# A change to a kernel

A Trainium2 kernel in raw Bass. Each change is traced through the code before it is run; then its result is given, and at the end why.

## The inputs

The reference program's inputs, by name, type and shape:

~~~text
L0_attn_a_x: float32 [8, 1024, 256]
L0_attn_a_in_proj_w: float32 [1024, 256]
L0_attn_a_in_proj_b: float32 [1024]
L0_attn_a_conv_w: float32 [512, 1, 4]
L0_attn_a_conv_b: float32 [512]
L0_attn_a_x_proj_w: float32 [32, 512]
L0_attn_a_x_proj_b: float32 [32]
L0_attn_a_dt_proj_w: float32 [512, 512]
L0_attn_a_dt_proj_b: float32 [512]
L0_attn_a_A_log: float32 [512, 16]
L0_attn_a_D_param: float32 [512]
L0_attn_a_out_proj_w: float32 [256, 512]
L0_attn_a_out_proj_b: float32 [256]
L0_attn_a_norm_alpha: float32 [256]
L0_attn_a_norm_bias: float32 [256]
L0_attn_a_in_norm_alpha: float32 [256]
L0_attn_a_in_norm_bias: float32 [256]
L0_attn_b_Wq: float32 [256, 256]
L0_attn_b_bq: float32 [256]
L0_attn_b_Wk: float32 [256, 256]
L0_attn_b_bk: float32 [256]
L0_attn_b_Wv: float32 [256, 256]
L0_attn_b_bv: float32 [256]
L0_attn_b_Wo: float32 [256, 256]
L0_attn_b_bo: float32 [256]
L0_ffn_router_w: float32 [16, 256]
L0_ffn_router_b: float32 [16]
L0_ffn_expert_w: float32 [16, 256, 256]
~~~

## The kernel

This version passes the check below. Parts that the changes do not touch are left out, as marked.

~~~python
import math
from contextlib import ExitStack
import concourse.bass as bass
from concourse import mybir
NB, L, D = 8, 1024, 256
E, N, TAPS = 512, 16, 4
P = 128
NT = L // P
NTILES = NB * NT
KD, EB = D // P, E // P
CH = 16
NC = P // CH
SL = CH + 1
ST = EB * N
# ... lines 15 to 18 left out
RB = 32
X, TOPK = 16, 6
# ... lines 21 to 23 left out
AHEAD = 64
def build(nc, dram, out):
    f32, bf16 = mybir.dt.float32, mybir.dt.bfloat16
    ALU, ACT, AX = mybir.AluOpType, mybir.ActivationFunctionType, mybir.AxisListType
    ctx = ExitStack()
    with ctx:
        def sb(name, shape, dt=f32):
            return ctx.enter_context(nc.sbuf_tensor(name, shape, dt))
        def sig(name):
            return ctx.enter_context(nc.semaphore(name))
# ... lines 34 to 52 left out
        be_row = sb("be_row", [P, D])
# ... lines 54 to 62 left out
        zr = [sb(f"zr{k}", [P, ST, P]) for k in range(2)]
        hb = [sb(f"hb{k}", [P, ST, SL]) for k in range(2)]
# ... lines 65 to 68 left out
        x1b = [sb(f"x1b{k}", [P, D]) for k in range(2)]
        xn = sb("xn", [P, D])
# ... lines 71 to 73 left out
        yg = sg
# ... lines 75 to 82 left out
        u = [sb(f"u{k}", [P, EB, P]) for k in range(2)]
        bcv = sb("bcv", [RB, P])
        st = sb("st", [P, 4, 6])
        mv = sb("mv", [P, 4, 2])
        r1a = [sb(f"r1a{k}", [P, 1]) for k in range(2)]
        r1b = [sb(f"r1b{k}", [P, 1]) for k in range(2)]
# ... lines 89 to 96 stand in the diff
        mxn = sb("mxn", [P, D])
        mxT = [sb(f"mxT{k}", [P, KD, P]) for k in range(2)]
        macc = [sb(f"macc{k}", [P, D]) for k in range(2)]
        mst = sb("mst", [P, 6])
        mmv = sb("mmv", [P, 2])
        ms = sb("ms", [P, 16])
        lgt = sb("lgt", [P, X])
        mx8 = sb("mx8", [P, 8])
        ex = sb("ex", [P, X + 2])
# ... lines 106 to 109 left out
        bias = prod[:].rearrange("p a b c -> p (a b c)")[:, 0:3 * P + D + EB]
        left = prod[:].rearrange("p a b c -> p (a b c)")[:, 1024:1024 + 3 * P + D]
        big = [t[:].rearrange("p a b -> p (a b)") for t in zr]
        AW = KD * L
# ... lines 114 to 116 left out
        r1, r2 = (half_major(1, n) for n in range(2))
# ... lines 118 to 123 left out
        NG = L // TG
# ... lines 125 to 127 left out
        def x_rows(n):
            return rows_of((hb, sz + u)[n // NT % 2], n % NT)
        def x3_rows(n):
            return rows_of((bbc, cbc)[n // NT % 2], n % NT)
        F0, F1, YP, G0, G1 = (ctx.enter_context(nc.psum_tensor(f"ps{k}", [P, 512], f32)) for k in range(5))
        trio = ctx.enter_context(nc.psum_tensor("ps_dA", [P, 3 * 512], f32))
# ... lines 134 to 140 stand in the diff
        GM, YT = (G0,), G1
        G4 = (G0, G1, F0, F1)
        XP = 512 - P
        QUAD = (BC, YP, F0, F1)
        s_w2, s_win, s_heavy = sig("s_w2"), sig("s_win"), sig("s_heavy")
# ... lines 146 to 155 stand in the diff
        dve_x = ("st", "mv", "nmm", "lgb", "nm", "router", "ac")
        act_x = ("ln", "rs", "nmr", "xn", "xTs", "ex")
        pe_x = ("xT", "lg", "mm")
        sp_x = ("o_even", "o_odd")
        dve_a = ("st", "mv", "xn", "qk1", "qk2", "hm", "cv", "qs", "ks", "s1", "s2", "hn", "cw", "cs", "cc", "mx", "nm",
                 "rs", "rl", "v", "kvm", "og", "x2", "x3")
        act_a = ("ln", "rn", "xTs", "pjs", "l1", "r1", "l2", "r2", "sa", "e", "kvs")
# ... lines 163 to 166 left out
        M = {n: sig("m_" + n) for n in dve_m + act_m + pool_m + pe_m + sp_m}
        R = {n: sig("x_" + n) for n in dve_x + act_x + pe_x + sp_x}
        R["o"] = (R["o_even"], R["o_odd"])
        A["x"] = (A["x_even"], A["x_odd"])
        def head_start(eng, *groups):
            for d, names in groups:
                for n in names:
                    eng.sem_inc(d[n], AHEAD)
# ... lines 175 to 201 left out
        def late_pair(s):
            q = LATE.index(s)
            return (NTILES - 2, X // 2 - HELD + q) if q < HELD else (NTILES - 1, q - HELD)
        def in_time(i, p):
            return not (isinstance(i, int) and i == NTILES + 1 and p >= X // 2 - HELD)
        F2 = (F0, YP)
        def early_tile(i, c, back=0):
            if not isinstance(i, int) or i < NTILES:
                return None
            n = (i - NTILES - 1) * NC + c + EARLY - back
            return n if 0 <= n < NT else None
        def norm_bank(n):
            return (F2 if n < NT else (F0, F1))[n % 2]
        def routed(b, t):
            n = (b - 1) * NT + t + 1
# ... lines 217 to 222 stand in the diff
            half, at, w = t0 // HT, t0 % HT, s1 - s0
            return (prod[:].rearrange("p n t e -> p e n t")[:, :, :, at:at + w],
                    hb[c % 2][:].rearrange("p (e n) s -> p e n s", e=EB)[:, :, :, s0:s1],
                    cbc[half][:, :, at:at + w].rearrange("p (e n) s -> p e n s", e=1).broadcast_to([P, EB, N, w]))
        block = ctx.enter_context(nc.Block())
        x2d, bcd = dram["x2d"], dram["bcd"]
        @block.sync
        def _(sp):
# ... lines 231 to 233 left out
            sp.wait_ge(M["xn"], AHEAD)
            sp.dma_start(xt[0][:], flat_tile(dram["x"], 0)).then_inc(M["x"], 16)
            sp.dma_start(bias, dram["biases"]).then_inc(s_bias, 16)
# ... lines 237 to 241 left out
            def passed():
                sp.sem_inc(s_passed, 1)
            def spread_rows(k, w, h):
                return bcd[k, h, w].partition_broadcast(P)
            def step(i, k, stages):
                if "S" in stages:
                    sp.wait_ge(M["bt"], AHEAD + i * NC)
                    sp.dma_start(bbc[1][:], spread_rows(k, 0, 1)).then_inc(M["bb1"], 16)
                if "B" in stages:
                    sp.wait_ge(M["x1"], AHEAD + i - 1)
# ... lines 252 to 255 left out
                if "L" in stages:
                    sp.wait_ge(M["xn"], AHEAD + i + 3)
                    sp.dma_start(xt[0][:], flat_tile(dram["x"], i + 3)).then_inc(M["x"], 16)
                if "G" in stages:
                    sp.wait_ge(M["bcv"], AHEAD + i + 2)
                    sp.dma_start(bcd[1 - k].rearrange("h w n t -> (w n) h t"),
                                 bcv[:].rearrange("r (h t) -> r h t", h=2)).then_inc(M["bcd"], 16)
# ... lines 263 to 276 left out
            def first_batch():
# ... lines 278 to 281 left out
                sp.wait_ge(M["y"], AHEAD + NTILES * 4)
                sp.dma_start(w_a, dram["w_qkvo"]).then_inc(s_wa, 16)
                sp.wait_ge(M["o4"], AHEAD + NTILES)
# ... lines 285 to 288 left out
            for k in range(2):
                sp.wait_ge(R["o"][k], AHEAD + NTILES // 2 * 16)
            for b in range(NB + 1):
# ... lines 292 to 294 left out
                for n in range(max(b - 1, 0) * NT, b * NT):
                    sp.wait_ge(R["ac"], AHEAD + (n + NTILES + 1) * (X + 1))
                    sp.dma_start(flat_tile(out, n), macc[n % 2][:]).then_inc(R["o"][n % 2], 16)
            for k in range(2):
                sp.wait_ge(R["o"][k], AHEAD + NTILES * 16)
        @block.gpsimd
        def _(g):
            head_start(g, (M, pool_m))
            TT = nc.gpsimd.tensor_tensor
# ... lines 304 to 306 left out
            def product(i, k, c):
                g.wait_ge(M["scan"], AHEAD + i * NC + c + 1)
# ... lines 309 to 320 left out
            def last_product(i):
                g.wait_ge(M["hs"], AHEAD + i + 1)
                multiply(NC - 1, CH, SL).then_inc(M["prodp"], 1)
            def inputs(i, k, c):
# ... lines 325 to 327 left out
                g.wait_ge(M["sq"], AHEAD + i * NC + c - 1)
                g.wait_ge(M["st0"], AHEAD + i * NC + c - 1)
                t0, half = c * CH, c // HC
                TT(hb[c % 2][:].rearrange("p (e n) s -> p e n s", e=EB)[:, :, :, 1:SL],
                   u[k][:, :, t0:t0 + CH].rearrange("p e (n s) -> p e n s", n=1).broadcast_to([P, EB, N, CH]),
                   bbc[half][:, :, t0 - half * HT:t0 - half * HT + CH].rearrange("p (e n) s -> p e n s", e=1)
                   .broadcast_to([P, EB, N, CH]), ALU.mult).then_inc(M["bt"], 1)
            def extra(i, k, c, stages):
                if c == 1 and "G" in stages:
                    g.wait_ge(M["ldt"], AHEAD + i + 2)
                    g.wait_ge(M["xcv"], AHEAD + i + 2)
                    TT(u[1 - k][:], dt[:], xcv[1 - k][:], ALU.mult).then_inc(M["u"], 1)
                if c == 3 and "G" in stages:
                    g.wait_ge(M["ss"], AHEAD + i + 2)
                    g.wait_ge(M["yg"], AHEAD + (i if "B" in stages else 0))
                    TT(sz[1 - k][:], zt[:], sg[:], ALU.mult).then_inc(M["sz"], 1)
                if c == 5 and "F" in stages:
                    g.wait_ge(M["sx"], AHEAD + i + 3)
                    g.wait_ge(M["sk"], AHEAD + (i + 1 if "S" in stages else 0))
                    TT(xcv[k][:], xc[:], sg[:], ALU.mult).then_inc(M["xcv"], 1)
            def step(i, k, stages):
                for c in range(NC):
                    if "S" in stages:
                        product(i, k, c)
                    extra(i, k, c, stages)
                    if c == NC - 1 and "S" in stages:
                        last_product(i)
                    if c < NC - 2 and "S" in stages:
                        inputs(i, k, c + 2)
                    if c >= NC - 2 and "G" in stages:
                        inputs(i + 1, 1 - k, c + 2 - NC)
            g.wait_ge(s_w, 16 * len(resident))
            pipeline(g, step)
        @block.scalar
        def _(a):
            act = nc.scalar.activation
            nc.scalar.preload_act_table_set("natural_log_exp_and_others")
            head_start(a, (M, act_m), (R, act_x), (A, act_a))
            a.wait_ge(s_w, 16 * len(resident))
            a.wait_ge(s_setup, 1)
            act(aneg[:], aneg[:], ACT.Exp).then_inc(s_aexp, 1)
            a.wait_ge(s_setup, 2)
            def decays(i, k, lo, hi):
                if lo == 0:
                    a.wait_ge(M["ldt"], AHEAD + i + 1)
                    a.wait_ge(M["dA"], AHEAD + (i - 1) * NC)
                for s in range(lo, hi):
                    last = act(zr[k][:, s, :], dt[:, s // N, :], ACT.Relu, bias=10.0, scale=aneg[:, s:s + 1])
                if hi == ST:
                    last.then_inc(M["zr"], 1)
            def exponentials(i, k, c):
                if c == 0:
                    a.wait_ge(M["zr"], AHEAD + i + 1)
                a.wait_ge(M["scan"], AHEAD + i * NC + c)
                act(dA3[:, :, 1:SL], zr[k][:, :, c * CH:(c + 1) * CH], ACT.Exp, bias=-10.0).then_inc(M["dA"], 1)
            def squares(i, c):
# ... lines 384 to 398 stand in the diff
                act(yT[:], YT[:, half * D:(half + 1) * D], ACT.Copy).then_inc(M["yt"], 1)
# ... lines 400 to 412 stand in the diff
                a.wait_ge(R["xT"], AHEAD + n + 1)
                a.wait_ge(R["mm"], AHEAD + (n - 1) * 8)
                act(flat(mxT[k]), bank[:, 0:D], ACT.Copy).then_inc(R["xTs"], 1)
            def route_init(n, k, x, stored):
                a.wait_ge(R["router"], AHEAD + n * ROUTER + 8)
                stored()
                a.wait_ge(R["ac"], AHEAD + n * (X + 1))
                act(macc[k][:], x, ACT.Identity, bias=ms[:, 12:13]).then_inc(R["ac"], 1)
            def route_exp(n):
                a.wait_ge(R["nm"], AHEAD + n + 1)
                act(ex[:, 0:X], lgt[:], ACT.Exp, bias=ms[:, 2:3], accum_out=ms[:, 3:4]).then_inc(R["ex"], 1)
            table = ["ln"]
            def ln_exp():
                if table[0] != "ln":
                    nc.scalar.preload_act_table_set("natural_log_exp_and_others")
                table[0] = "ln"
# ... lines 429 to 431 left out
            def norm_scale(n):
                k = n % 2
                ln_exp()
                a.wait_ge(A["mv"], AHEAD + n + 1)
                act(sc[:, 2 * k:2 * k + 1], mv[:, k, 1:2], ACT.Ln, bias=1e-5).then_inc(A["ln"], 1)
                a.wait_ge(A["ln"], AHEAD + n + 1)
                act(sc[:, 2 * k + 1:2 * k + 2], sc[:, 2 * k:2 * k + 1], ACT.Exp, scale=-0.5).then_inc(A["rn"], 1)
# ... lines 439 to 443 left out
            def step(i, k, stages):
                L_, F, G_, S_, B, X_ = (n in stages for n in "LFGSBX")
                kept = None
                if k == 0:
                    kept = (NT // 2 - 1 if (i + 2) % NT == 0 else 0) if isinstance(i, int) else i // 2 % (NT // 2)
                for c in range(NC):
                    if early_tile(i, c) is not None:
                        norm_scale(early_tile(i, c))
                    if early_tile(i, c, 1) is not None:
                        norm_copy(early_tile(i, c, 1))
                    if c == 0 and F:
                        a.wait_ge(M["nx"], AHEAD + i + 3)
# ... lines 456 to 467 stand in the diff
                        exponentials(i, k, c + 1)
# ... lines 469 to 479 stand in the diff
                        for j in range(KD):
                            act(xnT[:, j, :], F0[:, j * P:(j + 1) * P], ACT.Identity, bias=be_in[:, j:j + 1],
                                scale=ga_in[:, j:j + 1]).then_inc(M["xnTs"], 1)
                    if c == 1:
                        if isinstance(i, int) and i == -2:
                            a.wait_ge(s_zero, 1)
                        if F:
                            a.wait_ge(M["conv"], AHEAD + i + 2)
                            history, ends = xin[:, :, 0:TAPS - 1], xin[:, :, P:]
                            if kept is None:
                                act(history, ends, ACT.Copy).then_inc(M["carry"], 1)
                            else:
                                act(history, ends, ACT.Identity, scale=carry[:, bass.ds(kept, 1)]).then_inc(M["carry"], 1)
                        if X_:
                            route_copy(i - 2, k, F1)
                    if c == 2 and G_:
                        a.wait_ge(M["zb"], AHEAD + i + 2)
                        a.wait_ge(M["xcv"], AHEAD + i + 2)
                        a.wait_ge(M["op"], AHEAD + (i if B else 0))
                        act(sg[:], zt[:], ACT.Exp, scale=-1.0).then_inc(M["ez"], 1)
                        a.wait_ge(M["ez"], AHEAD + i + 2)
                        act(sg[:], sg[:], ACT.Ln, bias=1.0).then_inc(M["lz"], 1)
                        a.wait_ge(M["lz"], AHEAD + i + 2)
                        act(sg[:], sg[:], ACT.Exp, scale=-1.0).then_inc(M["ss"], 1)
# ... lines 504 to 516 stand in the diff
                            act(dtt[:], dtt[:], ACT.Exp).then_inc(M["edt"], 1)
                            a.wait_ge(M["edt"], AHEAD + i + 3)
                            a.wait_ge(M["u"], AHEAD + (i + 2 if G_ else 0))
                            act(dt[:], dtt[:], ACT.Ln, bias=1.0).then_inc(M["ldt"], 1)
                        if X_ and in_time(i, X // 2 - 1):
                            route_init(i - 2, k, x1b[k][:], lambda: a.wait_ge(R["o"][k], AHEAD + (i - 2 - k) * 8))
                    if G_ and c < NC - 1:
# ... lines 524 to 526 left out
                    if c == 5 and S_:
                        copy_sums(i, 0)
                    if c == 4 and F:
                        a.wait_ge(M["xcc"], AHEAD + i + 3)
                        a.wait_ge(M["sz"], AHEAD + (i + 2 if G_ else 0))
                        act(sg[:], xc[:], ACT.Exp, scale=-1.0).then_inc(M["ex"], 1)
                        a.wait_ge(M["ex"], AHEAD + i + 3)
                        act(sg[:], sg[:], ACT.Ln, bias=1.0).then_inc(M["lx"], 1)
                        a.wait_ge(M["lx"], AHEAD + i + 3)
                        act(sg[:], sg[:], ACT.Exp, scale=-1.0).then_inc(M["sx"], 1)
            step(-3, 1, "L")
# ... lines 538 to 541 left out
            def log_of(b, m, dst, mmd, done, c0):
# ... lines 543 to 546 left out
                act(dst[:, j, g], QUAD[m][:], ACT.Ln, bias=ac[:, c0 + j:c0 + j + 1]).then_inc(A[done], 1)
            def reciprocal_of(b, m, dst, ready, done):
# ... lines 549 to 551 left out
                act(dst[:, j, g], dst[:, j, g], ACT.Exp, scale=-1.0).then_inc(A[done], 1)
            def attend(b, s):
                if s < 12:
                    w, (j, g) = s // 4, group(s % 4)
                    a.wait_ge(A["pj"], AHEAD + b * 12 + s + 1)
                    o, bias = (qa, ka, va)[w][:, j, g], b_qkv[:, w, j:j + 1]
                    if w < 2:
                        sigmoid(o, QUAD[s % 4][:], bias=bias, accum_out=ac[:, s:s + 1]).then_inc(A["pjs"], 1)
                    else:
                        act(o, QUAD[s % 4][:], ACT.Identity, bias=bias).then_inc(A["pjs"], 1)
# ... lines 562 to 573 left out
                if s == 31:
                    for j in range(KD):
                        a.wait_ge(A["nm"], AHEAD + b + 1)
                        ln_exp()
                        act(xTa[:, j, :], xTa[:, j, :], ACT.Exp, bias=ac[:, 42 + j:43 + j], accum_out=ac[:, 44 + j:45 + j])\
                            .then_inc(A["e"], 1)
                if s in (33, 34):
                    for m in (0, 1) if s == 33 else (2, 3):
# ... lines 582 to 584 left out
                        sigmoid(r2[:, j, g], QUAD[m][:], bias=ac[:, 36 + j:37 + j]).then_inc(A["sa"], 1)
# ... lines 586 to 593 left out
            def slot(b, t, p):
                n, s = routed(b, t), t * (X // 2) + p
                if b < NB and s == 56:
                    attend(b, s)
                if n is not None:
                    r, k, x = n + NTILES, n % 2, x3_rows(n)
# ... lines 600 to 606 stand in the diff
                        ln_exp()
                        route_exp(r)
                if b < NB and s != 56:
                    attend(b, s)
                if b == 0 and t * (X // 2) + p == LATE[HELD - 1]:
                    route_init(NTILES - 1, 1, x1b[1][:], lambda: a.wait_ge(R["o"][1], AHEAD + (NTILES - 2) * 8))
                if n is not None and p == 7:
# ... lines 614 to 616 left out
        def _(pe):
# ... lines 618 to 620 left out
            def sum_states(i, h):
                products_done(pe, i, QUARTER_ENDS[h])
                if h % 2 == 0:
                    pe.wait_ge(M["yt"], AHEAD + i * 2 + h // 2)
# ... lines 625 to 628 left out
            def sums_back(i, half):
                pe.wait_ge(M["yt"], AHEAD + i * 2 + half + 1)
# ... lines 631 to 634 left out
            def route(n, k, bank):
                pe.wait_ge(R["xn"], AHEAD + n + 1)
# ... lines 637 to 663 left out
            def transposes(n):
                pe.wait_ge(A["xn"], AHEAD + n + 1)
# ... lines 666 to 669 left out
            def step(i, k, stages):
                F, S_, B, X_, Y = (n in stages for n in "FSBXY")
# ... lines 672 to 706 left out
                            pe.wait_ge(M["bcv"], AHEAD + min_tiles(i + 2, stages))
# ... lines 708 to 844 left out
            def slot(b, t, p):
                n = (b - 1) * NT + t
                if b == 0 and t * (X // 2) + p in LATE:
                    m, q = late_pair(t * (X // 2) + p)
                    if t * (X // 2) + p == LATE[0]:
                        pe.wait_ge(R["ac"], AHEAD + m * (X + 1) + 2 * q + 1)
                        pe.wait_ge(M["yt"], AHEAD + NTILES * 2)
# ... lines 852 to 864 left out
        def _(v):
            V = nc.vector
            TT, TS, STT = V.tensor_tensor, V.tensor_scalar, V.scalar_tensor_tensor
            head_start(v, (M, dve_m), (R, dve_x), (A, dve_a))
            V.memset(c_eps6[:], 1e-6)
            V.memset(ones[:], 1.0)
            V.memset(ex[:, X:X + 2], -1.0)
            V.memset(dA3[:, :, 0:1], 0.0).then_inc(s_setup, 1)
            v.wait_ge(s_w, 16 * len(resident))
            v.wait_ge(s_aexp, 1)
            TS(aneg[:], aneg[:], -1.0, None, ALU.mult).then_inc(s_setup, 1)
            def settle():
                v.sem_inc(s_settle, 1)
# ... lines 878 to 881 left out
            def scan(i, k, c):
                q = i * NC + c
                cur = hb[c % 2]
                v.wait_ge(M["dA"], AHEAD + q + 1)
                v.wait_ge(M["bt"], AHEAD + q + 1)
                v.wait_ge(M["st0"], AHEAD + q)
                states = cur[:].rearrange("p a b -> p (a b)")
                V.tensor_tensor_scan(states, dA, states, 0.0, ALU.mult,
                                     ALU.add).then_inc(M["scan"], 1)
            def reduce(i, c):
# ... lines 892 to 898 stand in the diff
                v.wait_ge(M["ne"], AHEAD + q + 1)
                products_done(v, i, c - 1)
                last = cur[:, :, CH:SL].rearrange("p (e n) s -> p e (n s)", e=EB)
                factor = nf.rearrange("p (e t) -> p e t", t=1).broadcast_to([P, EB, N])
                STT(nxt[:, :, 0:1].rearrange("p (e n) s -> p e (n s)", e=EB), factor, top, last, ALU.min, ALU.mult)\
                    .then_inc(M["st0"], 1)
                if c == NC - 1:
                    STT(last, factor, 1.0, last, ALU.min, ALU.mult).then_inc(M["hs"], 1)
            def route_norm1(n, x):
                V.bn_stats(mst[:], x).then_inc(R["st"], 1)
                v.wait_ge(R["st"], AHEAD + n + 1)
# ... lines 910 to 916 stand in the diff
                TT(lgt[:], bank[:, D:D + X], rb_row[:], ALU.add).then_inc(R["lgb"], 1)
            def route_scores(n):
                v.wait_ge(R["lgb"], AHEAD + n + 1)
                settle()
                V.max(mx8[:], lgt[:]).then_inc(R["router"], 1)
                v.wait_ge(R["router"], AHEAD + n * ROUTER + 1)
                TS(ms[:, 2:3], mx8[:, 0:1], -1.0, None, ALU.mult).then_inc(R["nm"], 1)
            def beside_mamba(n):
                return not isinstance(n, int) or n < NTILES - 2
            def route_step(n, step):
                if step == 0:
                    v.wait_ge(R["ex"], AHEAD + n + 1)
                    settle()
                    V.max(t8[:], ex[:, 0:X]).then_inc(R["router"], 1)
                elif step == 1:
                    v.wait_ge(R["router"], AHEAD + n * ROUTER + 2)
                    V.memset(t8[:, TOPK:8], -1.0).then_inc(R["router"], 1)
                elif step == 2:
                    V.tensor_reduce(ms[:, 5:6], t8[:, 0:TOPK], AX.X, ALU.add).then_inc(R["router"], 1)
                elif step == 3:
                    v.wait_ge(R["router"], AHEAD + n * ROUTER + 4)
                    TS(ms[:, 6:7], ms[:, 3:4], 1e-10, ms[:, 5:6], ALU.mult, ALU.add).then_inc(R["router"], 1)
                elif step == 4:
                    v.wait_ge(R["router"], AHEAD + n * ROUTER + 5)
                    TS(ms[:, 7:8], ms[:, 6:7], 1e-10, ms[:, 5:6], ALU.mult, ALU.max).then_inc(R["router"], 1)
                elif step == 5:
                    v.wait_ge(R["router"], AHEAD + n * ROUTER + 6)
                    V.reciprocal(ms[:, 8:10], ms[:, 6:8]).then_inc(R["router"], 1)
                elif step == 6:
                    v.wait_ge(R["router"], AHEAD + n * ROUTER + 7)
                    TS(ms[:, 12:13], ms[:, 5:6], ms[:, 8:9], 1e-10, ALU.mult, ALU.mult).then_inc(R["router"], 1)
                elif step == 7:
                    settle()
                    V.match_replace(rest_p if beside_mamba(n) else rest[:], t8[:], ex[:], 0.0).then_inc(R["router"], 1)
            def route_selection(n):
                v.wait_ge(R["router"], AHEAD + n * ROUTER + 9)
                if beside_mamba(n):
                    TT(selp_p, ex[:, 0:X], rest_p[:, 0:X], ALU.subtract).then_inc(R["router"], 1)
                else:
                    TT(selp[:], ex[:, 0:X], rest[:, 0:X], ALU.subtract).then_inc(R["router"], 1)
            def route_gate(n, k):
                v.wait_ge(R["router"], AHEAD + n * ROUTER + 10)
                TS(gate[k][:], selp_p if beside_mamba(n) else selp[:], ms[:, 9:10], None, ALU.mult).then_inc(R["router"], 1)
            def expert_sums(n, k, lo, hi, banks):
                if lo == 0:
                    v.wait_ge(R["router"], AHEAD + (n + 1) * ROUTER)
                for e in range(lo, hi):
                    v.wait_ge(R["mm"], AHEAD + n * 8 + e // 2 + 1)
                    v.wait_ge(R["ac"], AHEAD + n * (X + 1) + 1 + e)
                    STT(macc[k][:], banks[(e // 2) % len(banks)][:, (e % 2) * D:(e % 2 + 1) * D], gate[k][:, e:e + 1], macc[k][:],
                        ALU.mult, ALU.add).then_inc(R["ac"], 1)
            def columns(first, last):
                return ac[:, first:last]
            def sums(n):
                k = n % 2
                v.wait_ge(A["x"][n // NT % 2], AHEAD + (n // NT // 2 + 1) * NT * 16)
                V.bn_stats(st[:, k, :], x_rows(n)).then_inc(A["st"], 1)
            def moments(n):
                k = n % 2
                v.wait_ge(A["st"], AHEAD + n + 1)
                settle()
                V.bn_aggr(mv[:, k, :], st[:, k, :]).then_inc(A["mv"], 1)
            def norm(n):
                k = n % 2
                v.wait_ge(A["rn"], AHEAD + n + 1)
                v.wait_ge(A["xT"], AHEAD + n)
                TS(xn[:], x_rows(n), mv[:, k, 0:1], sc[:, 2 * k + 1:2 * k + 2], ALU.subtract, ALU.mult).then_inc(A["xn"], 1)
            def step(i, k, stages):
                L_, F, G_, S_, B, X_, Y = (n in stages for n in "LFGSBXY")
                if isinstance(i, int):
# ... lines 987 to 989 left out
                if isinstance(i, int) and i == 1:
# ... lines 991 to 994 left out
                def router(lo, hi):
                    if X_:
                        for s in range(lo, hi):
                            route_step(i - 2, s)
                def start(c):
                    if S_:
                        scan(i, k, c)
                    behind_scan(c)
                def behind_scan(c):
                    expert(c)
                    if early_tile(i, c) is not None:
                        sums(early_tile(i, c))
# ... lines 1007 to 1016 stand in the diff
                if G_:
# ... lines 1018 to 1028 stand in the diff
                    v.wait_ge(M["yb"], AHEAD + i * 2)
                    v.wait_ge(M["ldt"], AHEAD + (i + 2 if G_ else NTILES))
                    v.wait_ge(M["sz"], AHEAD + i)
                    v.wait_ge(M["xcv"], AHEAD + (i + 2 if G_ else NTILES))
                    TT(yg[:], YP[:].rearrange("p (t e) -> p e t", e=EB), sz[1 - k][:], ALU.mult).then_inc(M["yg"], 1)
                end(1)
                start(2)
                halfway(2)
                if B:
                    v.wait_ge(M["op"], AHEAD + i)
                    v.wait_ge(M["xr"], AHEAD + i * 16)
                    STT(closing, xt[1][:], r1b[1 - k][:], YP[:, 0:D], ALU.mult, ALU.add).then_inc(M["o2"], 1)
                    v.wait_ge(M["o2"], AHEAD + i)
                    V.bn_stats(st[:, 2, :], closing).then_inc(M["st3"], 1)
                    v.wait_ge(M["st3"], AHEAD + i)
# ... lines 1044 to 1063 stand in the diff
                if X_:
                    route_scores(i - 2)
                if F:
                    v.wait_ge(M["xi"], AHEAD + i + 3)
# ... lines 1068 to 1074 stand in the diff
                if B:
                    v.wait_ge(M["o4"], AHEAD + i)
                    v.wait_ge(R["ac"], AHEAD + (i - 3) * (X + 1) + 1)
                    TT(x1b[1 - k][:], closing, xt[1][:], ALU.add).then_inc(M["x1"], 1)
                if G_:
                    v.wait_ge(M["r1"], AHEAD + i + 2)
                    V.tensor_copy(r1b[1 - k][:], r1a[1 - k][:]).then_inc(M["keep"], 1)
                if F:
                    v.wait_ge(M["conv"], AHEAD + i + 3)
                    v.wait_ge(M["xcv"], AHEAD + i + 2)
                    TS(xc[:], bank4(F0), -40.0, None, ALU.max).then_inc(M["xcc"], 1)
                end(4)
                start(5)
# ... lines 1088 to 1093 stand in the diff
                    TS(zt[:], bank4(F1), -40.0, None, ALU.max).then_inc(M["zb"], 1)
                if L_:
                    v.wait_ge(M["x"], AHEAD + (i + 4) * 16)
                    V.bn_stats(st[:, 0, :], xt[0][:]).then_inc(M["st1"], 1)
                end(5)
                start(6)
                if L_:
                    v.wait_ge(M["st1"], AHEAD + i + 4)
                    settle()
                    V.bn_aggr(mv[:, 0, :], st[:, 0, :]).then_inc(M["mv1"], 1)
# ... lines 1104 to 1115 stand in the diff
                    v.wait_ge(M["xn"], AHEAD + i + 3)
                    V.reciprocal(sc[:, 7:8], sc[:, 6:7]).then_inc(M["sx1"], 1)
                    v.wait_ge(M["sx1"], AHEAD + i + 4)
# ... lines 1119 to 1124 stand in the diff
                    TS(dtt[:], bank4(F0), DT_TOP, DT_BOTTOM, ALU.min, ALU.max).then_inc(M["dtb"], 1)
                if F:
                    v.wait_ge(M["dtb"], AHEAD + i + 3)
                router(7, 8)
                if X_:
                    route_selection(i - 2)
                    route_gate(i - 2, k)
                end(7)
            step(-3, 1, "L")
            V.memset(hb[0][:, :, 0:1], 0.0)
            V.memset(xin[:], 0.0)
            V.memset(carry[:, 0:NT // 2 - 1], 1.0)
            V.memset(carry[:, NT // 2 - 1:], 0.0).then_inc(s_zero, 1)
            for dst, w in ((dcw, cw[:].rearrange("p e t -> p (e t)")), (ddp, dpar[:])):
                for m in range(dst.shape[1]):
                    last = TS(dst[:, m, :], ident[:], w[:, m:m + 1], None, ALU.mult)
# ... lines 1141 to 1143 left out
            V.tensor_copy(split[:], bias).then_inc(s_split, 1)
            v.wait_ge(s_split, 1)
            TT(left, bias[:, 0:3 * P + D], rows_of_split, ALU.subtract).then_inc(s_split, 1)
            v.wait_ge(s_split, 2)
            V.tensor_copy(rows_of_split[64:P, :], left[64:P, :]).then_inc(s_split, 1)
            v.wait_ge(s_split, 3)
            TT(left[96:P, :], left[96:P, :], rows_of_split[96:P, :], ALU.subtract).then_inc(s_split, 1)
            v.wait_ge(s_split, 4)
            V.tensor_copy(rows_of_split[96:P, :], left[96:P, :]).then_inc(s_zero, 1)
            for _ in range(72):
                settle()
            v.wait_ge(s_zero, 4)
            pipeline(v, step)
            def group(m):
                return m // NG, slice(m % NG * TG, (m % NG + 1) * TG)
            def head_masks(b, first, order, done):
                for m, c in enumerate(order):
                    TS(mats[:, first + m, :], hmask, columns(c, c + 1), None, ALU.mult).then_inc(A[done], 1)
            def weighted(b, ms_, src, dst, ready, done, c0):
                for m in ms_:
                    j, g = group(m)
                    v.wait_ge(A[ready], AHEAD + b * 4 + m + 1)
                    STT(dst[:, j, g], src[:, j, g], 1.0, dst[:, j, g], ALU.mult, ALU.mult,
                        accum_out=columns(c0 + m, c0 + m + 1)).then_inc(A[done], 1)
            def attend(b, s):
                if s == 9:
                    v.wait_ge(A["pjs"], AHEAD + b * 12 + 8)
                    V.tensor_reduce(columns(8, 12), columns(0, 8).rearrange("p (a g) -> p a g", g=NG), AX.X, ALU.add)\
                        .then_inc(A["qk1"], 1)
                    v.wait_ge(A["qk1"], AHEAD + b + 1)
                    TS(columns(12, 16), columns(8, 12), 1e-6, None, ALU.add).then_inc(A["qk2"], 1)
                    v.wait_ge(A["qk2"], AHEAD + b + 1)
                    head_masks(b, 0, (14, 15, 12, 13), "hm")
                if s == 13:
                    v.wait_ge(A["cv0"], AHEAD + b + 1)
                    V.tensor_copy(columns(16, 20), M1[:, 0:4]).then_inc(A["cv"], 1)
                if s in (17, 18):
                    weighted(b, (0, 1) if s == 17 else (2, 3), qa, r1, "r1", "qs", 20)
                if s in (20, 21):
                    weighted(b, (0, 1) if s == 20 else (2, 3), ka, r2, "r2", "ks", 24)
                if s == 22:
                    v.wait_ge(A["qs"], AHEAD + (b + 1) * 4)
                    v.wait_ge(A["ks"], AHEAD + (b + 1) * 4)
                    V.tensor_reduce(columns(28, 32), columns(20, 28).rearrange("p (a g) -> p a g", g=NG), AX.X, ALU.add)\
                        .then_inc(A["s1"], 1)
                    v.wait_ge(A["s1"], AHEAD + b + 1)
                    TS(columns(32, 36), columns(28, 32), 1e-6, None, ALU.add).then_inc(A["s2"], 1)
                    v.wait_ge(A["s2"], AHEAD + b + 1)
                    head_masks(b, 4, (34, 35, 32, 33), "hn")
                if s == 24:
                    v.wait_ge(A["cw0"], AHEAD + b + 1)
                    V.tensor_copy(columns(36, 40), M1[:, 0:4]).then_inc(A["cw"], 1)
                if s in (25, 26):
                    for m in (0, 1) if s == 25 else (2, 3):
# ... lines 1198 to 1200 left out
                        TS(xTa[:, j, g], QUAD[m][:], columns(38 + j, 39 + j), 1.0, ALU.add, ALU.min).then_inc(A["cs"], 1)
                if s == 27:
                    v.wait_ge(A["cs"], AHEAD + (b + 1) * 4)
                    TS(xTa, xTa, -1.0, None, ALU.max).then_inc(A["cc"], 1)
                if s in (28, 29):
                    j = s - 28
                    v.wait_ge(A["cc"], AHEAD + b + 1)
                    V.tensor_reduce(columns(40 + j, 41 + j), xTa[:, j, :], AX.X, ALU.max).then_inc(A["mx"], 1)
                if s == 29:
                    v.wait_ge(A["mx"], AHEAD + (b + 1) * KD)
                    TS(columns(42, 44), columns(40, 42), -1.0, None, ALU.mult).then_inc(A["nm"], 1)
                if s == 32:
                    v.wait_ge(A["e"], AHEAD + (b + 1) * KD)
                    V.reciprocal(columns(46, 48), columns(44, 46)).then_inc(A["rs"], 1)
                    v.wait_ge(A["rs"], AHEAD + b + 1)
                    TS(columns(48, 50), columns(46, 48), float(L), None, ALU.mult).then_inc(A["rl"], 1)
                if s in (33, 34):
                    j = s - 33
                    v.wait_ge(A["rl"], AHEAD + b + 1)
                    STT(va[:, j, :], xTa[:, j, :], columns(48 + j, 49 + j), va[:, j, :], ALU.mult, ALU.mult).then_inc(A["v"], 1)
                if s == 46:
                    v.wait_ge(A["kv0"], AHEAD + b + 1)
                    for j in range(KD):
                        TT(mats[:, 8 + j, :], M1[:, j * P:(j + 1) * P], hmask, ALU.mult).then_inc(A["kvm"], 1)
                if s in (48, 49):
                    for m in (0, 1) if s == 48 else (2, 3):
                        j, g = group(m)
                        v.wait_ge(A["om"], AHEAD + b * 4 + m + 1)
                        TT(r2[:, j, g], QUAD[m][:], r2[:, j, g], ALU.mult).then_inc(A["og"], 1)
# ... lines 1230 to 1323 left out
~~~

## The check

Each version is built for the chip and then run in the instruction-level simulator with its race detector on. The run must end, and the outputs must be finite and agree with the reference within bounds. A version can fail by a data race, a semaphore race, a deadlock, NaN or inf, wrong values, a read of memory that it has not written, or a refusal by the build. The simulator fills memory that was never written with NaN and refuses most reads of bytes that still belong to an earlier tile.

## Change 1, to the kernel above

~~~diff
--- before.py
+++ after.py
@@ -89,8 +89,8 @@
         carry = sb("carry", [P, NT // 2])
         sc = sb("sc", [P, 16])
         sq = sb("sq", [P, ST])
-        nrs = sb("nrs", [P, EB])
-        nrl = sb("nrl", [P, EB])
+        nrs = sb("nrs", [P, EB + 2])
+        nrl = sb("nrl", [P, EB + 2])
         zt = sb("zt", [P, EB, P])
         bo_row = zt[:, 0:KD, :].rearrange("p a b -> p (a b)")
         mxt = x1b
@@ -134,7 +134,8 @@
         BC, M1, M0 = (trio[:, b * 512:(b + 1) * 512] for b in range(3))
         dA = trio[:, 0:ST * SL]
         dA3 = dA.rearrange("p (a s) -> p a s", s=SL)
-        nf = trio[:, ST * SL + 16:ST * SL + 16 + EB]
+        roots = trio[:, ST * SL + 16:ST * SL + 16 + EB + 2]
+        nf = roots[:, 0:EB]
         rest_p, selp_p = F0[:, 0:X + 2], F0[:, 32:32 + X]
         closing = YP[:, 0:D]
         G = (G0, G1)
@@ -146,10 +147,10 @@
         s_bias, s_split = sig("s_bias"), sig("s_split")
         s_w, s_setup, s_aexp, s_zero = sig("s_w"), sig("s_setup"), sig("s_aexp"), sig("s_zero")
         s_settle, s_passed = sig("s_settle"), sig("s_passed")
-        dve_m = ("st1", "mv1", "vp", "den", "sx1", "nx", "keep", "xib", "zb", "xcc", "bcv", "dtb", "scan", "nr",
-                 "st0", "hs", "yg", "o2", "st3", "mv3", "vc3", "se3", "r3", "o3", "o4", "x1")
-        act_m = ("xn", "carry", "lnp", "r1", "qs", "xnTs", "ez", "lz", "ss", "ex", "lx", "sx", "edt", "ldt", "zr", "dA", "sq", "nl",
-                 "ne", "ln3", "sd3", "yt")
+        dve_m = ("st1", "mv1", "den", "sx1", "nx", "keep", "xib", "zb", "xcc", "bcv", "dtb", "scan", "nr",
+                 "st0", "hs", "yg", "o2", "st3", "mv3", "vc3", "se3", "r3", "o3", "o4", "x1", "qs", "r1", "ev", "rs", "rn")
+        act_m = ("xn", "carry", "xnTs", "ez", "lz", "ss", "ex", "lx", "sx", "edt", "ldt", "zr", "dA", "sq", "nl",
+                 "ne", "el", "ee", "yt")
         pool_m = ("sz", "xcv", "u", "bt", "prodp")
         pe_m = ("sk", "xnT", "xi", "z", "conv", "bc", "dtp", "y", "yb", "op")
         sp_m = ("x", "xr", "bcd", "bb0", "bb1", "cc0", "cc1")
@@ -217,6 +218,13 @@
             return n if 0 <= n < NTILES else None
         def flat(t):
             return t[:].rearrange("p a b -> p (a b)")
+        def extra_roots(c, stages):
+            if c == 6 and "L" in stages:
+                return 2
+            return 1 if (c == 3 and "B" in stages) or (c == 0 and "X" in stages) else 0
+        EDGES = [(-3, 6), (-2, 6), (-1, 6), (NTILES, 0), (NTILES, 3), (NTILES + 1, 0)]
+        def edge_of(i, c):
+            return EDGES.index((i, c)) if isinstance(i, int) and (i, c) in EDGES else None
         QUARTER_ENDS = (2, 4, 6, 7)
         def states_product(c, s0, s1):
             t0 = c * CH + s0 - 1
@@ -384,15 +392,21 @@
                 q = i * NC + c
                 a.wait_ge(M["scan"], AHEAD + q + 1)
                 act(sq[:], hb[c % 2][:, :, CH:SL].rearrange("p a b -> p (a b)"), ACT.Square).then_inc(M["sq"], 1)
-            def norms(i, c):
+            def norms(i, c, more):
                 q = i * NC + c
                 a.wait_ge(M["nr"], AHEAD + q + 1)
-                act(nrl[:], nrs[:], ACT.Ln, bias=1e-12).then_inc(M["nl"], 1)
+                act(nrl[:, 0:EB + more], nrs[:, 0:EB + more], ACT.Ln, bias=1e-30).then_inc(M["nl"], 1)
                 a.wait_ge(M["nl"], AHEAD + q + 1)
                 a.wait_ge(M["st0"], AHEAD + q)
                 if c == 0:
                     a.wait_ge(M["hs"], AHEAD + i)
-                act(nf, nrl[:], ACT.Exp, scale=-0.5, bias=math.log(10.0)).then_inc(M["ne"], 1)
+                act(roots[:, 0:EB + more], nrl[:, 0:EB + more], ACT.Exp, scale=-0.5, bias=math.log(10.0)).then_inc(M["ne"], 1)
+            def edge_norms(n, more):
+                a.wait_ge(M["ev"], AHEAD + n + 1)
+                act(nrl[:, EB:EB + more], nrs[:, EB:EB + more], ACT.Ln, bias=1e-30).then_inc(M["el"], 1)
+                a.wait_ge(M["el"], AHEAD + n + 1)
+                act(roots[:, EB:EB + more], nrl[:, EB:EB + more], ACT.Exp, scale=-0.5, bias=math.log(10.0))\
+                    .then_inc(M["ee"], 1)
             def copy_sums(i, half):
                 a.wait_ge(M["y"], AHEAD + i * 4 + 2 * half + 2)
                 a.wait_ge(M["yb"], AHEAD + i * 2 + half)
@@ -400,13 +414,13 @@
             def route_norm(n):
                 a.wait_ge(R["mv"], AHEAD + n + 1)
                 act(ms[:, 0:1], mmv[:, 1:2], ACT.Ln, bias=1e-5).then_inc(R["ln"], 1)
-                a.wait_ge(R["ln"], AHEAD + n + 1)
+                a.wait_ge(R["ln"], AHEAD + n - NTILES + 1)
                 act(ms[:, 1:2], ms[:, 0:1], ACT.Exp, scale=-0.5).then_inc(R["rs"], 1)
-                a.wait_ge(R["nmm"], AHEAD + n + 1)
-                a.wait_ge(R["rs"], AHEAD + n + 1)
+                a.wait_ge(R["nmm"], AHEAD + n - NTILES + 1)
+                a.wait_ge(R["rs"], AHEAD + n - NTILES + 1)
                 act(ms[:, 14:15], ms[:, 13:14], ACT.Identity, scale=ms[:, 1:2]).then_inc(R["nmr"], 1)
-            def route_norm2(n, x):
-                a.wait_ge(R["nmr"], AHEAD + n + 1)
+            def route_norm2(n, x, shift):
+                a.wait_ge(*shift)
                 a.wait_ge(R["xT"], AHEAD + n)
                 act(mxn[:], x, ACT.Identity, bias=ms[:, 14:15], scale=ms[:, 1:2]).then_inc(R["xn"], 1)
             def route_copy(n, k, bank):
@@ -456,12 +470,7 @@
                         a.wait_ge(M["xnT"], AHEAD + i + 2)
                         act(xn[:], xt[0][:], ACT.Identity, bias=sc[:, 13:14], scale=sc[:, 7:8]).then_inc(M["xn"], 1)
                     if c == 1 and X_:
-                        route_norm2(i - 2, x1b[k][:])
-                    if c == 3 and B:
-                        a.wait_ge(M["vc3"], AHEAD + i)
-                        act(sc[:, 9:10], sc[:, 8:9], ACT.Ln).then_inc(M["ln3"], 1)
-                        a.wait_ge(M["ln3"], AHEAD + i)
-                        act(sc[:, 10:11], sc[:, 9:10], ACT.Exp, scale=0.5).then_inc(M["sd3"], 1)
+                        route_norm2(i - 2, x1b[k][:], (M["rn"], AHEAD + i - 1))
                     if S_:
                         squares(i, c)
                     if S_ and c < NC - 1:
@@ -469,11 +478,11 @@
                     elif G_ and c == NC - 1:
                         exponentials(i + 1, 1 - k, 0)
                     if S_:
-                        norms(i, c)
+                        norms(i, c, extra_roots(c, stages))
+                    elif edge_of(i, c) is not None:
+                        edge_norms(edge_of(i, c), extra_roots(c, stages))
                     if c == 0 and B:
                         copy_sums(i - 1, 1)
-                    if c == 0 and X_:
-                        route_norm(i - 2)
                     if c == 0 and F:
                         a.wait_ge(M["xnT"], AHEAD + i + 3)
                         a.wait_ge(M["z"], AHEAD + i + 2)
@@ -504,13 +513,6 @@
                     if c == 3:
                         if X_:
                             route_exp(i - 2)
-                    if c == 6 and L_:
-                        a.wait_ge(M["vp"], AHEAD + (i + 4) * 2)
-                        act(sc[:, 2:4], sc[:, 0:2], ACT.Ln).then_inc(M["lnp"], 1)
-                        a.wait_ge(M["lnp"], AHEAD + i + 4)
-                        act(sc[:, 4:6], sc[:, 2:4], ACT.Exp, scale=0.5).then_inc(M["qs"], 1)
-                        a.wait_ge(M["keep"], AHEAD + (i + 2 if G_ else 0))
-                        act(r1a[1 - k][:], sc[:, 2:3], ACT.Exp, scale=-0.5).then_inc(M["r1"], 1)
                     if c == 7:
                         if F:
                             a.wait_ge(M["dtb"], AHEAD + i + 3)
@@ -600,7 +602,7 @@
                     if p == 0:
                         ln_exp()
                         route_norm(r)
-                        route_norm2(r, x)
+                        route_norm2(r, x, (R["nmr"], AHEAD + n + 1))
                     if p == 3:
                         route_copy(r, k, M0)
                     if p == 5:
@@ -892,7 +894,7 @@
                 q = i * NC + c
                 v.wait_ge(M["sq"], AHEAD + q + 1)
                 v.wait_ge(M["nl"], AHEAD + q)
-                V.tensor_reduce(nrs[:], sq[:].rearrange("p (e n) -> p e n", e=EB), AX.X, ALU.add).then_inc(M["nr"], 1)
+                V.tensor_reduce(nrs[:, 0:EB], sq[:].rearrange("p (e n) -> p e n", e=EB), AX.X, ALU.add).then_inc(M["nr"], 1)
             def bound(i, c, top=1.0):
                 q = i * NC + c
                 cur, nxt = hb[c % 2], hb[(c + 1) % 2]
@@ -910,7 +912,8 @@
                 settle()
                 V.bn_aggr(mmv[:], mst[:]).then_inc(R["mv"], 1)
                 v.wait_ge(R["mv"], AHEAD + n + 1)
-                v.wait_ge(R["nmr"], AHEAD + n)
+                v.wait_ge(R["nmr"], AHEAD + n - NTILES)
+                v.wait_ge(R["xn"], AHEAD + n)
                 TS(ms[:, 13:14], mmv[:, 0:1], -1.0, None, ALU.mult).then_inc(R["nmm"], 1)
             def route_logits(n, bank):
                 v.wait_ge(R["lg"], AHEAD + n + 1)
@@ -1007,10 +1010,15 @@
                         moments(early_tile(i, c))
                     if early_tile(i, c, 1) is not None:
                         norm(early_tile(i, c, 1))
+                def edge_values(c):
+                    if edge_of(i, c) is not None:
+                        v.sem_inc(M["ev"], 1)
                 def halfway(c):
                     if S_:
                         reduce(i, c)
                 def end(c):
+                    if edge_of(i, c) is not None:
+                        v.wait_ge(M["ee"], AHEAD + edge_of(i, c) + 1)
                     if S_:
                         bound(i, c, 1.0 if c < NC - 1 or fresh is None else carry[:, bass.ds(fresh, 1)])
                 start(0)
@@ -1018,11 +1026,17 @@
                     v.wait_ge(M["bc"], AHEAD + i + 2)
                     v.wait_ge(M["bcd"], AHEAD + (i + 1) * 16)
                     TS(bcv[:], F1[0:RB, XP:XP + P], b_xp[:], None, ALU.add).then_inc(M["bcv"], 1)
+                if X_:
+                    v.wait_ge(R["mv"], AHEAD + i - 1)
+                    v.wait_ge(R["xn"], AHEAD + i - 2)
+                    TS(nrs[:, EB:EB + 1], mmv[:, 1:2], 1e-5, 100.0, ALU.add, ALU.mult)
+                edge_values(0)
                 halfway(0)
+                end(0)
                 if X_:
-                    v.wait_ge(M["x1"], AHEAD + i - 1)
-                    route_norm1(i - 2, x1b[k][:])
-                end(0)
+                    V.tensor_copy(ms[:, 1:2], roots[:, EB:EB + 1]).then_inc(M["rs"], 1)
+                    v.wait_ge(M["rs"], AHEAD + i - 1)
+                    TS(ms[:, 14:15], mmv[:, 0:1], ms[:, 1:2], -1.0, ALU.mult, ALU.mult).then_inc(M["rn"], 1)
                 start(1)
                 halfway(1)
                 if B:
@@ -1044,20 +1058,13 @@
                     settle()
                     V.bn_aggr(mv[:, 2, :], st[:, 2, :]).then_inc(M["mv3"], 1)
                     v.wait_ge(M["mv3"], AHEAD + i)
-                    TS(sc[:, 8:9], mv[:, 2, 1:2], D / (D - 1.0), 1e-19, ALU.mult, ALU.max).then_inc(M["vc3"], 1)
+                    TS(nrs[:, EB:EB + 1], mv[:, 2, 1:2], 0.01 * D / (D - 1.0), 1e-21, ALU.mult, ALU.max).then_inc(M["vc3"], 1)
                     STT(closing, closing, mv[:, 2, 0:1], ga_row[:], ALU.subtract, ALU.mult).then_inc(M["o3"], 1)
                 end(2)
                 if S_:
                     scan(i, k, 3)
-                if B:
-                    v.wait_ge(M["sd3"], AHEAD + i)
-                    TS(sc[:, 11:12], sc[:, 10:11], 1e-6, None, ALU.add).then_inc(M["se3"], 1)
-                    v.wait_ge(M["se3"], AHEAD + i)
-                    V.reciprocal(sc[:, 12:13], sc[:, 11:12]).then_inc(M["r3"], 1)
-                    v.wait_ge(M["r3"], AHEAD + i)
-                    v.wait_ge(M["o3"], AHEAD + i)
-                    STT(closing, closing, sc[:, 12:13], be_row[:], ALU.mult, ALU.add).then_inc(M["o4"], 1)
                 behind_scan(3)
+                edge_values(3)
                 if X_:
                     route_logits(i - 2, F1)
                 halfway(3)
@@ -1068,7 +1075,17 @@
                     v.wait_ge(M["carry"], AHEAD + i + 3)
                     TT(xin[:, :, TAPS - 1:], bank4(F0), bias4(b_in[:]), ALU.add).then_inc(M["xib"], 1)
                 end(3)
-                start(4)
+                if B:
+                    TS(sc[:, 11:12], roots[:, EB:EB + 1], nrs[:, EB:EB + 1], 1e-6, ALU.mult, ALU.add).then_inc(M["se3"], 1)
+                    v.wait_ge(M["se3"], AHEAD + i)
+                    V.reciprocal(sc[:, 12:13], sc[:, 11:12]).then_inc(M["r3"], 1)
+                if S_:
+                    scan(i, k, 4)
+                if B:
+                    v.wait_ge(M["r3"], AHEAD + i)
+                    v.wait_ge(M["o3"], AHEAD + i)
+                    STT(closing, closing, sc[:, 12:13], be_row[:], ALU.mult, ALU.add).then_inc(M["o4"], 1)
+                behind_scan(4)
                 router(0, 2)
                 halfway(4)
                 router(2, 3)
@@ -1088,6 +1105,9 @@
                 router(3, 4)
                 halfway(5)
                 router(4, 5)
+                if B:
+                    v.wait_ge(M["x1"], AHEAD + i)
+                    V.bn_stats(mst[:], x1b[1 - k][:]).then_inc(R["st"], 1)
                 if F:
                     v.wait_ge(M["z"], AHEAD + i + 3)
                     v.wait_ge(M["sz"], AHEAD + (i + 2 if G_ else 0))
@@ -1104,12 +1124,15 @@
                 router(5, 6)
                 if L_:
                     v.wait_ge(M["mv1"], AHEAD + i + 4)
-                    TS(sc[:, 0:1], mv[:, 0, 1:2], 1e-5, None, ALU.add).then_inc(M["vp"], 1)
-                    TS(sc[:, 1:2], mv[:, 0, 1:2], D / (D - 1.0), 1e-30, ALU.mult, ALU.max).then_inc(M["vp"], 1)
+                    TS(nrs[:, EB:EB + 1], mv[:, 0, 1:2], 1e-5, 0.01, ALU.add, ALU.mult)
+                    TS(nrs[:, EB + 1:EB + 2], mv[:, 0, 1:2], 0.01 * D / (D - 1.0), 1e-32, ALU.mult, ALU.max)
+                edge_values(6)
                 halfway(6)
                 router(6, 7)
                 end(6)
                 if L_:
+                    TT(sc[:, 4:6], roots[:, EB:EB + 2], nrs[:, EB:EB + 2], ALU.mult).then_inc(M["qs"], 1)
+                    TS(r1a[1 - k][:], roots[:, EB:EB + 1], 0.01, None, ALU.mult).then_inc(M["r1"], 1)
                     v.wait_ge(M["qs"], AHEAD + i + 4)
                     TS(sc[:, 6:7], sc[:, 4:5], 1e-6, sc[:, 5:6], ALU.mult, ALU.add).then_inc(M["den"], 1)
                     v.wait_ge(M["den"], AHEAD + i + 4)
@@ -1119,6 +1142,10 @@
                     TS(sc[:, 13:14], mv[:, 0, 0:1], sc[:, 7:8], -1.0, ALU.mult, ALU.mult).then_inc(M["nx"], 1)
                 start(7)
                 halfway(7)
+                if B:
+                    v.wait_ge(R["st"], AHEAD + i)
+                    settle()
+                    V.bn_aggr(mmv[:], mst[:]).then_inc(R["mv"], 1)
                 if F:
                     v.wait_ge(M["dtp"], AHEAD + i + 3)
                     v.wait_ge(M["ldt"], AHEAD + (i + 2 if G_ else 0))
~~~

### Trace

**Step 1. The hunks, in order.**
- `nrs` and `nrl` grow from 4 to 6 columns (SBUF).
- `roots` is a 6-column view of `trio` at ST*SL+16 = 1104, so columns 1104 to 1109. `nf` is its first four.
- The name lists drop `vp`, `lnp`, `ln3` and `sd3`. `qs` and `r1` move to DVE; `ev`, `rs`, `rn` (DVE) and `el`, `ee` (ACT) are new.
- `extra_roots`, `EDGES` and `edge_of` are new helpers.
- `norms` handles EB+more columns with bias 1e-30. `edge_norms` is new.
- `route_norm` counts shift by NTILES. `route_norm2` takes its wait as an argument.
- ACT loses its mamba LN roots, and `route_norm` at c = 0.
- The DVE `reduce` writes `nrs[:, 0:EB]`. `route_norm1` gains an xn wait.
- DVE gains `edge_values`, waits on `ee`, and the root arithmetic at c = 0, 3 and 6. `bn_stats`/`bn_aggr` on `mst`/`mmv` move to c = 5 and 7 of the B step. `o4` moves behind scan 4.

**Step 2. Are the formulas equal?** A root is 10/sqrt(q).
- L: q = 0.01(v+1e-5), so the root is 100/sqrt(v+1e-5). Root*q is sqrt(v+1e-5), and 0.01*root is the reciprocal root.
- B: q = 0.01*v*D/(D-1), so root*q is the deviation, and 1e-6 is added as before.
- X: q = 100(v+1e-5), so the root is directly 1/sqrt(v+1e-5), copied to `ms[:, 1:2]`.
- With q = 0 in a state norm, Ln(1e-30) is about -69 and the Exp about 1e16, which is finite, and `bound` applies `ALU.min`.

The values agree.

**Step 3. Are the operands legal?** `TT(sc[:, 4:6], roots..., nrs..., ALU.mult)` has one PSUM and one SBUF input. The Trainium skill's PSUM page allows a VectorE instruction one PSUM tensor input, and pointer scalars do not count. The outputs are SBUF or fp32 PSUM. Nothing is refused here.

**Step 4. Semaphore counts of the router.**
- Step i = 1 (first B): x1 reaches AHEAD+1, `bn_stats` gives st 1, and c = 7 gives mv 1.
- Step i = 2 (first X): waits are mv AHEAD+1 and xn AHEAD+0. `rs` and `rn` become 1, and ACT waits rn AHEAD+1.
- Step NTILES+1: mv AHEAD+NTILES, made by B at i = NTILES.

In attention r = NTILES+n. `R["ln"]`, `nmm`, `rs` and `nmr` are now incremented only there, so AHEAD+r-NTILES+1 = AHEAD+n+1. The st and mv counts continue from NTILES. The counts match.

**Step 5. Could the new waits close a cycle?** At steady c = 0 DVE issues the X product, then `reduce` (nr). ACT does `norms` (ne), then DVE `end(0)`, then rn. ACT takes rn only at c = 1. At NTILES, c = 3, `edge_values(3)` precedes `route_scores` on DVE, and `edge_norms` precedes `route_exp` on ACT, so ee is reached before `end(3)`. At c = 0, `edge_norms` stands before `copy_sums`, as `norms` does in a steady step. The hidden PE lines cannot be followed, but no printed cycle appears.

**Step 6. The shared scratch between its users.** `nrs[:, 4]` is written at c = 0, 2 and 6. ACT's reads belong to the norms at c = 0, 3 and 6, and `end` waits for ne or ee of each before the next write; DVE's own reads carry `se3` and `qs`, and DVE waits for these before it writes `nrs[:, 4]` again. `ms[:, 1:2]` and `ms[:, 14:15]` are rewritten after `R["xn"], AHEAD + i - 2`, so the previous `route_norm2` has read them. `r1a` and its reader `r1b` are both on DVE now. `mst` and `mmv` have only DVE users in mamba. These are ordered, two accesses by DVE itself through DVE's waits on its own increments, such as `r1`, `R["st"]`, `R["mv"]` and `st0`.

**Step 7. How does ACT learn, with S running, that the extra column is ready?** The TS carries no increment, but `reduce` follows on the same queue and carries `nr` on its own completion. VectorE's queue is strict FIFO, and `decays` uses the same form (only `last` increments). This signal is attached to an engine instruction behind the write.

**Step 8. And at an edge, with no S?** Take (-3, 6). DVE issues `TS(nrs[:, EB:EB + 1], ...)` and `TS(nrs[:, EB + 1:EB + 2], ...)`, both without increment. Then `edge_values(6)` issues `v.sem_inc(M["ev"], 1)`. `halfway(6)` is empty without S, and `end(6)` waits ee.

ACT's `edge_norms` waits ev AHEAD+1, then Ln reads `nrs[:, 4:6]`. The only link from the TS to the Ln is this bare increment. The Trainium skill's PSUM page states that sequencer-only instructions (semaphore operations) wait for earlier instructions to be dispatched, not completed, and that a trailing increment of this kind is no completion signal.

So ev may rise while the second TS is still in the pipe. The same holds at (-2, 6), (-1, 6), (NTILES, 0) and (NTILES+1, 0). At (NTILES, 3) STTs stand between, and `expert_sums` in `behind_scan(3)` waits on `R["ac"]` from one issued after the write, so there the write is complete before the increment. The removed `vp` and `vc3` waits used increments attached to the writes; `vc3` is still incremented but nobody waits on it. This is an unordered write and read of `nrs`.

**Step 9. Is the printed use of `sem_inc` elsewhere a counterexample?** `settle()` always follows a wait on an attached increment or stands as filler, and `head_start` runs before any data. None carries data to another engine in the printed lines, so they do not show that `sem_inc` waits for the pipe.

**Step 10. The PSUM bank of `roots`.** Column 1104 lies in the third bank of `trio` (1024 to 1535), where dA's columns 1024 to 1087 also lie. In a steady step DVE reads `roots` before the next scan, and ACT's next exponentials wait for that scan.

At (-1, 6) there is no scan. DVE reads `roots` after ee with the TT and the `r1a` TS. ACT's next trio write is `exponentials(i + 1, 1 - k, 0)` at c = 7, with waits `zr` (its own) and `scan` at AHEAD+0, already met by the head start. Nothing printed orders DVE's read before this write in the same bank and the same partitions. The bytes differ, and if lines 524 to 526 hold decays they spread the two in time, but they give no order.

**Step 11. Weighing.** Arithmetic, counts, operand rules and steady-state order hold. The faults are in the edge steps. The first met is (-3, 6): `nrs` handed from DVE to ACT by a bare `sem_inc`. The second is (-1, 6): DVE's read of `roots` against ACT's write of dA in one bank. Both are missing orders, so the race detector is expected to report a data race. The doubt is whether the simulator orders an engine's `sem_inc` behind its earlier instructions.

Verdict before the run: it fails with a data race (chance of passing: 36 in 100).

### Result

The version failed with a data race.

~~~text
RaceCondition: Single-core race (core 0)
READ(nrs) without proper synchronization with prior op WRITE(nrs) which is DVE instruction #8, but this READ is only synchronized with DVE instructions through #7.
Prior Instruction I-12192 : DVE TensorScalarPtr wait:S[m_mv1]>=65 out=[dt.float32@nrs_set+4:[[6, 128], [1, 1]]] in=[dt.float32@mv_set+1:[[8, 128], [1, 1]], 0.00001, 0.01] op0=AluOpType.add reverse0=False op1=AluOpType.mult reverse1=False apply_transpose=False is_tensor_scalar_addr=False is_scalar_tensor_tensor=False is_tensor_tensor_scan=False negate_second_output=False 
Current Instruction I-1583 : ACT Activation wait:S[m_ev]>=65 out=[dt.float32@nrl_set+4:[[6, 128], [1, 2]]] in=[dt.float32@nrs_set+4:[[6, 128], [1, 2]], 0.000000000000000000000000000001, 1, 0] func=ActivationFunctionType.Ln  update:S[m_el]++1
~~~

## Trying a fix

Step 8 found this fault. `I-12192` is the first `nrs` write of (-3, 6), DVE instruction #8; `I-1583` is the Ln in `edge_norms`, released by the bare `m_ev` increment that vouches only through #7. Every edge needs completion. Step 10's unordered read of `roots` at (-1, 6) is closed too.

~~~diff
--- before.py
+++ after.py
@@ -477,4 +477,6 @@
                         exponentials(i, k, c + 1)
                     elif G_ and c == NC - 1:
+                        if not S_:
+                            a.wait_ge(M["r1"], AHEAD + i + 4)
                         exponentials(i + 1, 1 - k, 0)
                     if S_:
@@ -1011,7 +1013,7 @@
                     if early_tile(i, c, 1) is not None:
                         norm(early_tile(i, c, 1))
-                def edge_values(c):
+                def edge_values(c, last):
                     if edge_of(i, c) is not None:
-                        v.sem_inc(M["ev"], 1)
+                        last.then_inc(M["ev"], 1)
                 def halfway(c):
                     if S_:
@@ -1030,6 +1032,5 @@
                     v.wait_ge(R["mv"], AHEAD + i - 1)
                     v.wait_ge(R["xn"], AHEAD + i - 2)
-                    TS(nrs[:, EB:EB + 1], mmv[:, 1:2], 1e-5, 100.0, ALU.add, ALU.mult)
-                edge_values(0)
+                    edge_values(0, TS(nrs[:, EB:EB + 1], mmv[:, 1:2], 1e-5, 100.0, ALU.add, ALU.mult))
                 halfway(0)
                 end(0)
@@ -1065,5 +1066,7 @@
                     scan(i, k, 3)
                 behind_scan(3)
-                edge_values(3)
+                if edge_of(i, 3) is not None:
+                    v.wait_ge(M["vc3"], AHEAD + i)
+                    v.sem_inc(M["ev"], 1)
                 if X_:
                     route_logits(i - 2, F1)
@@ -1126,6 +1129,5 @@
                     v.wait_ge(M["mv1"], AHEAD + i + 4)
                     TS(nrs[:, EB:EB + 1], mv[:, 0, 1:2], 1e-5, 0.01, ALU.add, ALU.mult)
-                    TS(nrs[:, EB + 1:EB + 2], mv[:, 0, 1:2], 0.01 * D / (D - 1.0), 1e-32, ALU.mult, ALU.max)
-                edge_values(6)
+                    edge_values(6, TS(nrs[:, EB + 1:EB + 2], mv[:, 0, 1:2], 0.01 * D / (D - 1.0), 1e-32, ALU.mult, ALU.max))
                 halfway(6)
                 router(6, 7)
~~~

At five edges the last write itself now raises `ev`; at (NTILES, 3) the bare increment follows a wait on `vc3`, whose count there is AHEAD + NTILES. There are still six `ev` increments. At (-1, 7) `r1` stands at AHEAD + 3, and only instructions after `ee` lead to it, so the new wait closes no printed cycle. The remaining risk is a fault in left-out lines that the early stop hid; a pass is likelier than not. Chance of passing: 80 in 100.

The patched version passed the check.

The run confirms that the race on `nrs` is gone; the patched version was not run on a chip. It cures the fault: five edges raise `ev` on the write's completion, the sixth after a wait on `vc3`. The `r1` wait closes step 10's gap, but no run tested it alone. It gives up the overlap of ACT's first `dA` write with DVE's reading of `roots`. At (NTILES, 3) `ev` could instead ride on the write, in place of `vc3`.

## Why change 1 failed

The deciding rule is on the Trainium skill's PSUM page: a sequencer-only increment waits for earlier instructions to be dispatched, not completed. Before the change, ACT waited on `vp` and `vc3`, both attached to the DVE writes that its Ln read. In steady steps `reduce`, queued behind the TS, carries `nr` on its completion.

By that page a chip can be harmed too: Ln may read `nrs` before the write lands (not run).

The trace in hindsight. The forecast was right, and step 8 decided it. The message names the first TS, while step 8 stressed the second; both are unordered there.

The doubt in step 11, whether the simulator orders `sem_inc` behind earlier work, is settled: it does not.

The second fault, step 10, is not shown by any run. The patched version has `a.wait_ge(M["r1"], AHEAD + i + 4)` under `if not S_`, which orders ACT's write behind DVE's reads of `roots`.

Step 5 left the hidden PE lines open, and step 10 the hidden lines that may hold decays.

To carry over. When a separate `sem_inc` is to tell another engine that a producer has finished, check that the issuing engine has first drained, or has waited on the completion of that producer or of a later compute instruction in its in-order queue. Look above all at edge steps, where the following instruction that usually carries the increment is absent.
